# A change to a kernel

A Trainium2 kernel in Tile. Each change is traced through the code before it is run; then its result is given, and at the end why.

## The inputs

From the reference program:

~~~python
kernel_name = 'mk_gnn_resnorm_d4_gnn_r32_0a8a3d'
~~~

The reference program's inputs, by name, type and shape:

~~~text
x: float32 [3125, 256]
src: int32 [50000]
dst: int32 [50000]
edge_attr_10: float32 [50000, 10]
edge_attr_4: float32 [50000, 4]
L0_gnn_w_in: float32 [256, 256]
L0_gnn_b_in: float32 [256]
L0_gnn_ln1_g: float32 [2, 256]
L0_gnn_ln1_b: float32 [2, 256]
L0_gnn_ln2_g: float32 [2, 256]
L0_gnn_ln2_b: float32 [2, 256]
L0_gnn_wq: float32 [2, 256, 256]
L0_gnn_bq: float32 [2, 256]
L0_gnn_wk: float32 [2, 256, 256]
L0_gnn_bk: float32 [2, 256]
L0_gnn_wv: float32 [2, 256, 256]
L0_gnn_bv: float32 [2, 256]
L0_gnn_wo: float32 [2, 256, 256]
L0_gnn_bo: float32 [2, 256]
L0_gnn_w1: float32 [2, 256, 1024]
L0_gnn_b1: float32 [2, 1024]
L0_gnn_w2: float32 [2, 1024, 256]
L0_gnn_b2: float32 [2, 256]
L1_gnn_W: float32 [256, 64]
L1_gnn_Wl: float32 [4, 64]
L1_gnn_Wr: float32 [4, 64]
L1_gnn_b: float32 [64]
L2_gnn_W1: float32 [256, 256]
L2_gnn_b1: float32 [256]
L2_gnn_W2: float32 [256, 256]
L2_gnn_b2: float32 [256]
L2_gnn_a: float32 [1]
L3_gnn_w_00_0: float32 [64, 64]
L3_gnn_w_11_0: float32 [64, 64]
L3_gnn_w_01_1: float32 [64, 64]
L3_gnn_w_10_1: float32 [64, 64]
L3_gnn_fc_w1: float32 [10, 64]
L3_gnn_fc_w2: float32 [64, 1]
~~~

## The kernel

This version passes the check below. Parts that the changes do not touch are left out, as marked.

~~~python
import math
from contextlib import ExitStack
import concourse.bass as bass
import concourse.tile as tile
from concourse import mybir
from concourse.masks import make_identity
F32 = mybir.dt.float32
I32 = mybir.dt.int32
I16 = mybir.dt.int16
BF16 = mybir.dt.bfloat16
AF = mybir.ActivationFunctionType
ALU = mybir.AluOpType
AX = mybir.AxisListType
PSUM = bass.MemoryType.PSUM
DRAM = bass.MemoryType.DRAM
P = 128
D = 256
N = 3125
NN = 25
NP = NN * P
E = 50000
NT = 391
EP = NT * P
G = 5
NC = 16
TC = 25
CE = TC * P
H = 8
DH = D // H
FF = 1024
LAYERS = 2
H1, D1 = 4, 64
# ... lines 33 to 37 left out
NHI, NLO = NP // 64, 64
# ... lines 39 to 41 left out
CAP = S * P
SL = 8
W = 40
ER = 408
EL = ER * P
# ... lines 47 to 54 left out
RS = 1280
FILL = 4, 5
FILLED = 60, 220, NT
PARTS = ((0, 6), (6, 6), (12, 5))
PARTS_L = PARTS[0], (6, 2)
GP = 3
class Order:
    pass
class General:
    def __init__(self, ctx, tc, a, shared):
# ... lines 65 to 67 left out
        self.dram = ctx.enter_context(tc.tile_pool(name="dram", bufs=1, space=DRAM))
# ... lines 69 to 148 left out
            ones = cp.tile([NHI, NLO], F32, name="ones")
# ... lines 150 to 189 left out
            before = cp.tile([P, NT], F32, name="before")
# ... lines 191 to 236 left out
        group = "scatter_" + tag
# ... lines 238 to 247 left out
        o.rows = k.tile([P, NT, width], F32, name="rows_" + tag)
# ... lines 249 to 291 left out
    def sums_table(self, tag, width, fill=None):
# ... lines 293 to 301 left out
    def edge_sums(self, o, table, width, load, mult, extra=None):
        nc, tc = self.nc, self.tc
        to = table[:EP, :].rearrange("(p j) f -> p j f", p=P)
        with tc.tile_pool(name="es", bufs=2) as sp, \
                tc.tile_pool(name="esk", bufs=2, space=PSUM) as pk, \
                tc.tile_pool(name="eso", bufs=3, space=PSUM) as po:
# ... lines 308 to 319 left out
                    acc = po.tile([P, 512], F32, name="acc")
# ... lines 321 to 339 left out
        acc = psum.tile([P, width], F32, name="carry")
# ... lines 341 to 346 left out
        rows = self.dram.tile([NC * TC, P], F32, name="key_rows")
# ... lines 348 to 479 left out
    def attention_block(self, l, h, s_self, tables, o, key_rows):
        nc, tc, a = self.nc, self.tc, self.a
        q_tab, k_tab, v_tab = tables
        scale = 1.0 / math.sqrt(DH)
        W = D + H
        sums = self.sums_table(f"att{l}", W + H, (W, -BIG))
        with ExitStack() as at:
            ep = at.enter_context(tc.tile_pool(name="att2", bufs=1))
# ... lines 488 to 528 left out
        with ExitStack() as at:
# ... lines 530 to 534 left out
            b1 = cp.tile([P, FF // P], F32, name="b1f")
# ... lines 536 to 541 left out
            with tc.tile_pool(name="agg1", bufs=1) as gp, tc.tile_pool(name="agg", bufs=2) as sp, \
# ... lines 543 to 556 left out
                rz = gp.tile([P, NN, H], F32, name="rz")
# ... lines 558 to 580 left out
            with tc.tile_pool(name="ffn", bufs=2) as sp, \
                    tc.tile_pool(name="ffnp", bufs=2, space=PSUM) as pp:
                for t0, n in NODE_GROUPS:
# ... lines 584 to 594 left out
                    hid = sp.tile([P, FF // P, 4 * P], F32, name="hid")
# ... lines 596 to 622 left out
    def layer0(self, h, s_self, tables, o):
        nc, tc = self.nc, self.tc
        key_rows = self.chunk_keys(o)
        for l in range(LAYERS):
            if l:
                tables, _ = self.qkv(l, h, s_self)
# ... lines 629 to 642 left out
    def layer1(self, o):
        nc, tc, a = self.nc, self.tc, self.a
        W = D + H1
# ... lines 646 to 648 left out
        with tc.tile_pool(name="l1w", bufs=1) as cp, tc.tile_pool(name="l1s", bufs=2) as sp, \
# ... lines 650 to 654 left out
            for t in range(NN):
# ... lines 656 to 661 left out
                y_p = pp.tile([P, D1 + 2 * H1], F32, name="y_p")
# ... lines 663 to 691 left out
        with tc.tile_pool(name="l1n1", bufs=1) as cp, tc.tile_pool(name="l1n", bufs=2) as sp, \
# ... lines 693 to 697 left out
            bf = b.rearrange("p h d -> p (h d)")
            mv = cp.tile([P, NN, 2], F32, name="mv_x")
            for t in range(NN):
                res = sp.tile([P, W], F32, name="res1")
                self.node_sums(o, sums, last, t, res, W, sp, pp)
                rz = sp.tile([P, H1], F32, name="rz1")
                nc.vector.tensor_scalar(rz, res[:, D:], 1e-12, None, op0=ALU.max)
                nc.vector.reciprocal(rz, rz)
                y = sp.tile([P, D], F32, name="y1")
# ... lines 707 to 710 left out
                neg = sp.tile([P, D], F32, name="neg")
# ... lines 712 to 732 left out
    def prelu(self, out, y, slope, sp):
        nc = self.nc
        neg = sp.tile([P, D], F32, name="neg2")
        nc.vector.tensor_scalar(neg, y, 0.0, slope, op0=ALU.min, op1=ALU.mult)
        nc.vector.scalar_tensor_tensor(out, y, 0.0, neg, op0=ALU.max, op1=ALU.add)
    def layer2(self, by_src, by_dst):
        nc, tc, a = self.nc, self.tc, self.a
        with tc.tile_pool(name="l2", bufs=1) as lp:
# ... lines 741 to 743 left out
            for n in (1, 2):
# ... lines 745 to 747 left out
                with tc.tile_pool(name="l2w", bufs=1) as cp, tc.tile_pool(name="l2s", bufs=2) as sp, \
                        tc.tile_pool(name="l2p", bufs=2, space=PSUM) as pp:
                    w = self.weight(cp, a[f"L2_gnn_W{n}"], "l2_W")
                    for t in range(NN):
                        xt = self.transposed(pp, sp, src[:, t, :], "xt3")
                        y_p = pp.tile([P, D], F32, name="y2_p")
# ... lines 754 to 785 left out
    def layer3(self, o, out):
        nc, tc, a = self.nc, self.tc, self.a
        M = 64
# ... lines 789 to 791 left out
        with tc.tile_pool(name="l3w", bufs=1) as cp, tc.tile_pool(name="l3s", bufs=2) as sp, \
# ... lines 793 to 802 left out
            for t in range(NN):
# ... lines 804 to 809 left out
                y_p = pp.tile([P, 2, 4, M], F32, name="y3_p")
# ... lines 811 to 848 left out
    def run(self, out):
# ... lines 850 to 852 left out
        with tc.tile_pool(name="h", bufs=1) as hp:
            h = hp.tile([P, NN, D], F32, name="h")
            s_self = hp.tile([P, NN, H], F32, name="s_self")
            with tc.tile_pool(name="ed", bufs=1) as ep:
# ... lines 857 to 874 left out
                tables, scores = self.qkv(0, h, s_self)
# ... lines 876 to 898 left out
class Sorted(General):
# ... lines 900 to 946 left out
        for n, rows, dt in (("d", self.dst_rows, I16), ("s", self.src_rows, I32)):
# ... lines 948 to 952 left out
    def counts(self, k, cp, sp, raw):
# ... lines 954 to 956 left out
        self.put0 = k.tile([P, NT], I32, name="put0")
# ... lines 958 to 965 left out
        nc.vector.scalar_tensor_tensor(code, d, float(NP), src, op0=ALU.mult, op1=ALU.add)
        more = cp.tile([P, NT], BF16, name="more")
        seen = cp.tile([P, NT], BF16, name="seen")
# ... lines 969 to 984 left out
        nc.vector.tensor_scalar(away, seen, 0.0, None, op0=ALU.is_gt)
        pad = cp.tile([P, NT], F32, name="pad")
        nc.vector.tensor_scalar(pad, d, float(NP), None, op0=ALU.is_ge)
        nc.vector.tensor_max(away, away, pad)
        behind = cp.tile([P, NT], F32, name="behind")
        nc.gpsimd.iota(behind, pattern=[[1, NT]], base=NP * NP, channel_multiplier=NT,
                       allow_small_or_imprecise_dtypes=True)
# ... lines 992 to 995 left out
    def clear(self, z, c):
        rows = self.mat[:NP * NP, :].rearrange("(p c) o -> p (c o)", p=P)
# ... lines 998 to 1000 left out
    def zeros(self):
        z = self.keep.tile([P, ZB], BF16, name="zmat")
        self.nc.vector.memset(z, 0.0)
        self.mat = self.dram.tile([NP * NP + EP, 1], BF16, name="mat")
        return z
    def fill(self, put, j, behind=None):
        tc = self.tc
        with tc.issue_after(behind.ins) if behind else ExitStack():
            ins = tc.nc.gpsimd.indirect_dma_start(
                out=self.mat, out_offset=bass.IndirectOffsetOnAxis(ap=put, axis=0),
                in_=self.count[:, j:j + 1], in_offset=None)
        tc.declare_no_dep(ins.ins, group="fill", reason="each place is written once")
        tc.add_to_no_dep_group("fill", ins.ins)
    def load_weights(self, l):
# ... lines 1015 to 1021 left out
        w.b1 = cp.tile([P, FF // P], F32, name="b1f")
# ... lines 1023 to 1039 left out
    def load_qkv(self, l, cp):
# ... lines 1041 to 1055 left out
        def fold(pp):
            rows = cp.tile([P, D // P, P], F32, name="ln_rows")
# ... lines 1058 to 1067 left out
    def layernorm(self, sp, out, src, gain=None, bias=None):
        nc = self.nc
        mv = sp.tile([P, 2], F32, name="mv")
        self.stats(sp, src, mv)
        r = sp.tile([P, 1], F32, name="rstd")
        nc.scalar.activation(r, mv[:, 1:2], AF.Sqrt, bias=self.eps)
        nc.vector.reciprocal(r, r)
        nc.vector.tensor_scalar(out, src, mv[:, 0:1], r, op0=ALU.subtract, op1=ALU.mult)
        if gain is not None:
            nc.vector.tensor_mul(out, out, gain)
            nc.vector.tensor_add(out, out, bias)
    def normalized(self, sp, out, src):
# ... lines 1080 to 1087 left out
        nc.scalar.activation(out, src, AF.Identity, scale=r, bias=m)
    def qkv_tile(self, w, t, h, sp, pp, mp):
        xn = sp.tile([P, D], F32, name="xn")
        self.normalized(sp, xn, h)
        self.qkv_rows(w, t, xn, sp, pp, mp)
    def qkv_rows(self, w, t, xn, sp, pp, mp):
# ... lines 1094 to 1096 left out
        for c0, n in ((0, 2 * D), (2 * D, D)):
            y_p = mp.tile([P, 2 * D], F32, name="mm")
            for k in range(D // P):
                nc.tensor.matmul(y_p[:, :n], xt[:, k, :], w.w[:, k, c0:c0 + n], start=(k == 0), stop=(k == 1))
            nc.vector.tensor_add(y[:, c0:c0 + n], y_p[:, :n], w.b[:, c0:c0 + n])
        nc.sync.dma_start(w.kv[t * P:(t + 1) * P, :], y[:, D:])
        q = sp.tile([P, 3, D], BF16, name="q3")
        self.split(sp, q, y[:, :D])
# ... lines 1105 to 1115 left out
    def project_all(self, w, xs, wi, b, z, sp, ip, pp, mp, beside):
        nc = self.nc
        last = None
        for t in range(NN):
# ... lines 1120 to 1126 left out
            for c in range(2 * t, min(2 * t + 2, NP * NP // P // ZC)):
# ... lines 1128 to 1130 left out
            if last is not None:
                self.qkv_rows(w, t - 1, last, sp, pp, mp)
# ... lines 1133 to 1135 left out
            next(beside, None)
        self.qkv_rows(w, NN - 1, last, sp, pp, mp)
        for t in range(NN - LATE, NN):
            self.edges_of(t)
    def scales(self, sp, mv, n):
        nc = self.nc
        r = sp.tile([P, GP], F32, name="rstd")
        nc.scalar.activation(r[:, :n], mv[:, :n, 1], AF.Sqrt, bias=self.eps)
        yield
        nc.vector.reciprocal(r[:, :n], r[:, :n])
# ... lines 1146 to 1148 left out
    def feed(self, hs, tiles, w, nxt, sp, hp, tp, mp):
        nc, n = self.nc, len(tiles)
        K = range(D // P)
        def turned(out, src):
            t = tp.tile([P, D // P, P], F32, name="xt_p")
            for k in K:
                nc.tensor.transpose(t[:, k, :], src[:, k * P:(k + 1) * P], self.ident)
            nc.scalar.copy(out, t)
# ... lines 1157 to 1159 left out
        r, m = yield from self.scales(sp, mv, n)
        xn = hp.tile([P, GP, D], F32, name="xn3")
        for i in range(n):
            nc.scalar.activation(xn[:, i, :], hs[:, i, :], AF.Identity, scale=r[:, i:i + 1], bias=m[:, i:i + 1])
        yield
        xt = hp.tile([P, D // P, GP, P], F32, name="xt2")
        for i in range(n):
            turned(xt[:, :, i, :], xn[:, i, :])
            yield
        hid = hp.tile([P, FF // P, GP * P], F32, name="hid")
        for f in range(FF // P):
            y_p = mp.tile([P, 2 * D], F32, name="mm")
# ... lines 1172 to 1178 stand in the diff
            x0 = hp.tile([P, GP, D], F32, name="xn3")
            for i, u in enumerate(tiles):
                nc.sync.dma_start(x0[:, i, :], self.a["x"][u * P:(u + 1) * P, :])
        for i, u in enumerate(tiles):
            h = hs[:, i, :]
            nc.vector.tensor_add(h, h, w.b2)
            y_p = mp.tile([P, 2 * D], F32, name="mm")
            for f in range(FF // P):
                nc.tensor.matmul(y_p[:, :D], hid[:, f, i * P:(i + 1) * P], w.w2[:, f, :],
# ... lines 1188 to 1194 stand in the diff
                nc.sync.dma_start(self.h[u * P:(u + 1) * P, :], h)
            self.stats(sp, h, mv[:, i, :])
            yield
        r, m = yield from self.scales(sp, mv, n)
        xn = hp.tile([P, GP, D], F32, name="xn3")
        for i, u in enumerate(tiles):
            nc.scalar.activation(xn[:, i, :], hs[:, i, :], AF.Identity, scale=r[:, i:i + 1], bias=m[:, i:i + 1])
            if nxt is None:
                nc.sync.dma_start(self.h[u * P:(u + 1) * P, :], xn[:, i, :])
        yield
        if nxt is None:
            l1 = self.l1
            for i, u in enumerate(tiles):
                xt = sp.tile([P, D // P, P], F32, name="xt")
                turned(xt, xn[:, i, :])
                yield
                y_p = mp.tile([P, 2 * D], F32, name="mm")
                for k in K:
                    nc.tensor.matmul(y_p[:, :D1 + 2 * H1], xt[:, k, :], l1.w[:, k, :], start=(k == 0), stop=(k == 1))
                yt_p = mp.tile([P, 2 * D], F32, name="mm")
                for k in K:
                    nc.tensor.matmul(yt_p[:D1, :P], l1.w[:, k, :D1], xt[:, k, :], start=(k == 0), stop=(k == 1))
                nc.vector.tensor_copy(l1.xa[:, u, :D1], y_p[:, :D1])
                nc.vector.tensor_copy(l1.er[:, u, :], y_p[:, D1:D1 + 2 * H1])
                yt = sp.tile([D1, P], F32, name="yt")
                nc.scalar.copy(yt, yt_p[:D1, :P])
                nc.sync.dma_start(l1.yt[:, u * P:(u + 1) * P], yt)
                yield
            return
        for i, u in enumerate(tiles):
            xt = sp.tile([P, D // P, P], F32, name="xt")
            turned(xt, xn[:, i, :])
            yield
            y = hp.tile([P, 3 * D], F32, name="qkv")
            for c0, c in ((0, 2 * D), (2 * D, D)):
                y_p = mp.tile([P, 2 * D], F32, name="mm")
                for k in K:
                    nc.tensor.matmul(y_p[:, :c], xt[:, k, :], nxt.w[:, k, c0:c0 + c], start=(k == 0), stop=(k == 1))
                nc.vector.tensor_add(y[:, c0:c0 + c], y_p[:, :c], nxt.b[:, c0:c0 + c])
                if c0 == 0:
                    q = hp.tile([P, 3, D], BF16, name="q3")
                    nc.scalar.copy(q[:, 0, :], y[:, :D])
                yield
# ... lines 1238 to 1240 left out
            nc.scalar.copy(q[:, 1, :], rest)
# ... lines 1242 to 1245 left out
            nc.sync.dma_start(nxt.q[u * P:(u + 1) * P, :], q.rearrange("p a f -> p (a f)"))
            yield
    def attend(self, l, qw):
        tc, a, plain = self.tc, self.a, self.nc
        nc = self.nc = InOrder(tc)
        scale = 1.0 / math.sqrt(DH)
        L, KV = D + H, 2 * D + H
        with ExitStack() as at:
            pool = lambda n, b, **k: at.enter_context(tc.tile_pool(name=n, bufs=b, **k))
            kp, op, ep, sp, hp = pool("kv", 7), pool("ohp", 3), pool("oht", 2), pool("sm", 2), pool("hidp", 1)
# ... lines 1256 to 1267 stand in the diff
                if t < NN and i < len(self.parts_of(t)):
                    s0, n = self.parts_of(t)[i]
                    kv = kp.tile([P, PARTS[0][1], KV], F32, name="kv")
                    for s in range(n):
                        last = self.gather(kv[:, s, :2 * D], qw.kv, self.src[:, t, s0 + s:s0 + s + 1])
                    tiles[t].kv.append(kv)
                    behind_all[0] = last
                    return last
            def start(t):
                if t >= NN:
                    return
                s = tiles[t] = Shared()
# ... lines 1280 to 1282 left out
                s.keys = ep.tile([P, CAP], I16, name="keys", bufs=1)
# ... lines 1284 to 1288 left out
            def members(t):
                if t >= NN:
                    return
                s = tiles[t]
                s.oht = ep.tile([P, CAP], BF16, name="oht")[:, :s.n * P]
# ... lines 1294 to 1297 left out
            def scores(t):
                s = tiles[t]
                s.sc = sp.tile([P, S, H], F32, name="sc")[:, :s.n]
                for i, (h0, hn) in enumerate(self.parts_of(t)):
                    kv = s.kv[i]
                    for s0 in range(0, hn, 2):
                        n = min(2, hn - s0)
                        qe = qp.tile([P, 2, D], F32, name="qe")
                        for u in range(n):
                            for k in range(3):
                                nc.tensor.matmul(qe[:, u, :], s.slots[:, h0 + s0 + u, :], s.q[:, k, :],
                                                 start=(k == 0), stop=(k == 2))
                        nc.vector.tensor_mul(kv[:, s0:s0 + n, :D], kv[:, s0:s0 + n, :D], qe[:, :n, :])
                    nc.vector.tensor_reduce(s.sc[:, h0:h0 + hn, :],
                                            kv[:, :hn, :D].rearrange("p s (h d) -> p s h d", d=DH),
                                            AX.X, ALU.add)
                    if l == 0 and i == 0:
                        before = ep2.tile([P, S, 3 * H], F32, name="te")
                        nc.tensor.matmul(before[:, 0, :1], self.lower, self.deg[:, t:t + 1], start=True, stop=True)
                    if l == 0 and i == 1:
                        nc.vector.tensor_copy(self.row[:, t:t + 1], before[:, 0, :1])
                    pump(1)
                edges = self.scores[t % 2]
                nc.sync.dma_start(edges[:s.n * P, :].rearrange("(p s) h -> p s h", s=s.n), s.sc)
                behind = fetch(t + 1, 0) or behind_all[0]
                for c in range(FILLED[l] + t * FILL[l], FILLED[l] + (t + 1) * FILL[l]):
                    self.fill(self.put0[:, c:c + 1], c, behind)
                s.mine = sp.tile([P, W, H], F32, name="mine")
                behind_all[0] = nc.gpsimd.indirect_dma_start(
                    out=s.mine.rearrange("p w h -> p (w h)"), out_offset=None, in_=edges,
                    in_offset=bass.IndirectOffsetOnAxis(ap=self.row[:, t:t + 1], axis=0))
                s.vt = sp.tile([P, D], F32, name="vt")
                nc.sync.dma_start(s.vt, qw.kv[t * P:(t + 1) * P, D:])
            def maxima(t):
                s = tiles[t]
# ... lines 1333 to 1335 left out
                nc.vector.tensor_add(s.mine, s.mine, pen[:, :, None].to_broadcast([P, W, H]))
# ... lines 1337 to 1352 left out
            def weights(t):
# ... lines 1354 to 1360 left out
                for i, (h0, hn) in enumerate(self.parts_of(t)):
                    oh = op.tile([P, PARTS[0][1], P], F32, name="oh")
                    nc.vector.tensor_tensor(oh[:, :hn], self.iota[:, None, :].to_broadcast([P, hn, P]),
                                            self.key[:, t, h0:h0 + hn, None].to_broadcast([P, hn, P]),
                                            op=ALU.is_equal)
                    s.oh.append(oh)
            def values(t, i):
                s = tiles[t]
                if i >= len(s.kv):
                    return
                h0, hn = self.parts_of(t)[i]
                kv = s.kv[i]
                if i == 0:
                    s.acc = ap.tile([P, L], F32, name="acc")
                v = kv[:, :hn, D:2 * D].rearrange("p s (h d) -> p s h d", d=DH)
                nc.vector.tensor_mul(v, v, kv[:, :hn, 2 * D:, None].to_broadcast([P, hn, H, DH]))
                for u in range(hn):
                    nc.tensor.matmul(s.acc, s.oh[i][:, u, :], kv[:, u, D:], start=(h0 + u == 0), stop=(h0 + u == s.n - 1))
                fetch(t + 2, i + 1) if i + 1 < len(PARTS) else None
            def normal(t):
                s = tiles[t]
                rz = sp.tile([P, H], F32, name="rz")
                nc.vector.tensor_add(rz, s.cs, s.acc[:, D:])
                nc.vector.reciprocal(rz, rz)
                has = sp.tile([P, 1], F32, name="has")
                nc.vector.tensor_scalar(has, self.deg[:, t:t + 1], 0.0, None, op0=ALU.is_gt)
                nc.vector.tensor_scalar(rz, rz, has, None, op0=ALU.mult)
                head = [P, H, DH]
                vh = s.vt.rearrange("p (h d) -> p h d", d=DH)
                nc.vector.tensor_add(s.vt, s.vt, s.acc[:, :D])
                nc.vector.tensor_mul(vh, vh, rz[:, :, None].to_broadcast(head))
            def project(t):
                s = tiles[t]
                y_p = mp.tile([P, 2 * D], F32, name="mm")
                for k in range(D // P):
                    nc.tensor.matmul(y_p[:, :D], s.at[:, k, :], w.wo[:, k, :], start=(k == 0), stop=(k == 1))
                return y_p
            def put(t, y_p):
                s = tiles.pop(t)
                nc.vector.tensor_add(s.h, s.h, w.bo)
                nc.vector.tensor_add(s.h, s.h, y_p[:, :D])
                group.append(t)
                if len(group) == GP or t >= NN - 3:
                    work.append(self.feed(s.hs[:, t % GP + 1 - len(group):], list(group), w, nxt, sp, hp, tp, mp))
                    if t < NN - 2:
                        work.extend(self.radial(sp, mp) for _ in range(2 if t < GP else 1))
                    group.clear()
# ... lines 1408 to 1415 left out
            for t in range(NN + 2):
                p, pp = t - 1, t - 2
                start(t + 1)
                if 0 <= pp < NN:
                    s = tiles[pp]
# ... lines 1421 to 1424 left out
                if t < NN:
                    scores(t)
                    if t == 0:
                        fetch(1, 1)
                        fetch(1, 2)
                        w.fold(mp)
                    if t == 1:
                        nxt.fold(mp) if nxt else self.l1.fold(mp, tp)
                if 0 <= p < NN:
                    maxima(p)
                if 0 <= pp < NN:
                    normal(pp)
                    pump(1)
                    s = tiles[pp]
                    s.at = sp.tile([P, D // P, P], F32, name="xt")
                    t_p = tp.tile([P, D // P, P], F32, name="xt_p")
                    for k in range(D // P):
                        nc.tensor.transpose(t_p[:, k, :], s.vt[:, k * P:(k + 1) * P], self.ident)
                    nc.scalar.copy(s.at, t_p)
                if 0 <= p < NN:
# ... lines 1445 to 1452 stand in the diff
                    if i == 0 and 0 <= pp < NN:
                        put(pp, y_p)
                    pump(2 if l else 3) if t < NN else pump(8)
                if 0 <= p < NN:
                    s = tiles[p]
                    vh = s.vt.rearrange("p (h d) -> p h d", d=DH)
# ... lines 1459 to 1464 stand in the diff
        nc, a = self.nc, self.a
        l1, cp, wp = self.l1, self.k1, self.wp
        l1.w = wp.tile([P, D // P, D1 + 2 * H1], F32, name="l1_w")
        nc.sync.dma_start(l1.w[:, :, :D1], a["L1_gnn_W"].rearrange("(k p) f -> p k f", p=P))
        l1.wr = cp.tile([D1, 2 * H1], F32, name="l1_wr")
        nc.sync.dma_start(l1.wr[:, :H1], a["L1_gnn_Wr"])
        nc.sync.dma_start(l1.wr[:, H1:], a["L1_gnn_Wl"])
        nc.vector.memset(l1.xa[:, :, D1:], 1.0)
        def fold(mp, tp):
            t = tp.tile([P, D // P, P], F32, name="xt_p")
            for k in range(D // P):
                nc.tensor.transpose(t[:D1, k, :], l1.w[:, k, :D1], self.ident)
            wt = wp.tile([D1, D // P, P], F32, name="l1_wt")
            nc.vector.tensor_copy(wt, t[:D1])
            p = mp.tile([P, 2 * D], F32, name="mm")
# ... lines 1480 to 1483 left out
    def layer0(self, qw):
        nc = self.nc
        self.scores = []
        z = self.wp.tile([P, H], F32, name="zs")
        nc.vector.memset(z, 0.0)
        for i in range(2):
            t = self.dram.tile([CAP + P, H], F32, name=f"scores{i}")
            nc.sync.dma_start(t[CAP:, :], z)
            self.scores.append(t)
# ... lines 1493 to 1495 left out
    def split(self, sp, parts, src, name="rest"):
        nc = self.nc
        nc.scalar.copy(parts[:, 0, :], src)
        r = sp.tile([P, parts.shape[-1]], F32, name=name)
        nc.vector.tensor_sub(r, src, parts[:, 0, :])
        nc.scalar.copy(parts[:, 1, :], r)
        nc.vector.tensor_sub(parts[:, 2, :], r, parts[:, 1, :])
    def layer1(self, parts):
        nc, tc, a = self.nc, self.tc, self.a
        A1 = D1 + 1
        mat = self.mat[:NP * NP, :].rearrange("(d s) o -> d (s o)", s=NP)
        with ExitStack() as at:
            pool = lambda n, b, **k: at.enter_context(tc.tile_pool(name=n, bufs=b, **k))
            cp = pool("l1c", 1)
            xe = cp.tile([P, NN, H1, A1], F32, name="xe")
            fe = cp.tile([P, NN, 2 * H1], F32, name="fe")
# ... lines 1512 to 1514 left out
            bf = b.rearrange("p h d -> p (h d)")
            l1 = self.l1
            er, xa = l1.er, l1.xa
            yt = cp.tile([D1, NP], F32, name="yt_s")
            for c in range(0, NP, 5 * P):
                nc.sync.dma_start(yt[:, c:c + 5 * P], l1.yt[:, c:c + 5 * P])
            wlb = cp.tile([D1, H1, P], F32, name="l1_wlb")
            nc.vector.tensor_copy(wlb, l1.wr[:, H1:, None].to_broadcast([D1, H1, P]))
            ones = cp.tile([P, 1], F32, name="l1_one")
            nc.vector.memset(ones, -1.0)
# ... lines 1525 to 1527 left out
            nc.vector.tensor_sub(half, self.ident[:2 * H1, H1:2 * H1], self.ident[:2 * H1, :H1])
            nc.vector.tensor_scalar(half, half, 0.4, None, op0=ALU.mult)
            fr, mid = cp.tile([P, NN, H1], F32, name="fr"), cp.tile([P, H1], F32, name="l1_mid")
            with tc.tile_pool(name="l1f", bufs=1, space=PSUM) as fp:
                top_p = fp.tile([2 * H1, P], F32, name="top_p")
                nc.tensor.transpose(top_p, top, self.ident)
                most = cp.tile([2 * H1, 1], F32, name="l1_most")
                nc.vector.tensor_reduce(most, top_p, AX.X, ALU.max)
                rows = cp.tile([2 * H1, P], F32, name="l1_rows")
                nc.vector.tensor_copy(rows, most.to_broadcast([2 * H1, P]))
                mid_p = fp.tile([P, H1], F32, name="mid_p")
                nc.tensor.matmul(mid_p, rows, half, start=True, stop=True)
# ... lines 1540 to 1542 left out
            for h in range(H1):
                nc.scalar.activation(fr[:, :, h], er[:, :, h], AF.Exp, scale=0.8, bias=mid[:, h:h + 1])
            nc.scalar.activation(fe, er, AF.Exp, scale=0.2)
            for h in range(H1):
                nc.vector.tensor_mul(xe[:, :, h, :], xa, fe[:, :, h:h + 1].to_broadcast([P, NN, A1]))
            lp, ep, mp, op, sp = pool("l1l", 2), pool("l1e", 4), pool("l1m", 4), pool("l1o", 1), pool("l1n", 2)
            ap, pp = pool("l1a", 1, space=PSUM), pool("l1t", 2, space=PSUM)
            def scores(s0, h0):
                el = lp.tile([P, 2, RS], F32, name="el")
                for h in range(2):
                    for c in range(s0, min(s0 + RS, NP), 512):
                        n = min(512, s0 + RS - c, NP - c)
                        e_p = pp.tile([P, 512], F32, name="r_p")
                        nc.tensor.matmul(e_p[:, :n], wlb[:, h0 + h, :], yt[:, c:c + n], start=True, stop=True)
# ... lines 1557 to 1569 stand in the diff
                        for c in range(0, R, 512):
                            acc = ap.tile([A1, 512], F32, name=f"acc{h - h0}_{c}")
                            accs[h, c] = acc
                    el = els.pop()
                    beside = self.edge_weights(sp, pp) if (s0, h0) == blocks[1] else iter(())
                    for t in range(NN):
                        if t == NN // 2 and (s0, h0) != blocks[-1]:
# ... lines 1577 to 1582 stand in the diff
                        nc.sync.dma_start(m[:, :R], mat[t * P:(t + 1) * P, s0:s0 + R])
                        for h in (h0, h0 + 1):
                            e = ep.tile([P, RS], F32, name="e")
                            nc.scalar.activation(e[:, :R], el[:, h - h0, :R], AF.Relu, scale=fr[:, t, h:h + 1],
                                                 bias=ones)
                            nc.vector.scalar_tensor_tensor(e[:, :R], e[:, :R], 1.0, m[:, :R],
                                                           op0=ALU.add, op1=ALU.mult)
                            for c in range(0, R, 512):
# ... lines 1591 to 1623 stand in the diff
        mat = self.mat[:NP * NP, :].rearrange("(d s) o -> d (s o)", s=NP)
        n = CT * P
        chunks = [(c * CT, CT) for c in range(NN // CT)]
        if last:
            alone = mp.tile([P, CT, n], BF16, name="m2t", bufs=3).rearrange("p c (x o) -> p (c x) o", o=P)
            nc.sync.dma_start(alone, mat[:, NP - P:].rearrange("(b p) o -> p b o", p=P))
            chunks[-1:] = [(NN - CT, CT - 1), (NN - 1, 1)]
# ... lines 1631 to 1656 stand in the diff
        nc, tc, a = self.nc, self.tc, self.a
        with ExitStack() as at:
            pool = lambda n, b, **k: at.enter_context(tc.tile_pool(name=n, bufs=b, **k))
            cp, mp, sp = pool("l2c", 1), pool("l2m", 8), pool("l2s", 2)
            ap, pp = pool("l2a", 1, space=PSUM), pool("l2p", 1, space=PSUM)
            slope = self.bcast(cp, a["L2_gnn_a"], 1, "slope")
            ws = [self.weight(cp, a[f"L2_gnn_W{n}"], f"l2_W{n}") for n in (1, 2)]
            bs = [self.bcast(cp, a[f"L2_gnn_b{n}"], D, f"l2_b{n}") for n in (1, 2)]
            mids = cp.tile([P, NN, 3, D], BF16, name="mids")
            num = cp.tile([P, NN, 5], F32, name="num2")
            out_inv = cp.tile([P, NN], F32, name="out_inv")
            def summed(acc, scale):
                y = sp.tile([P, D], F32, name="y2")
                nc.scalar.activation(y, acc[:, :D], AF.Copy, scale=scale)
                nc.vector.scalar_tensor_tensor(y, acc[:, D:], scale, y, op0=ALU.mult, op1=ALU.add)
# ... lines 1672 to 1675 left out
            for n in (0, 1):
                def to_dst(t, acc):
                    y = summed(acc, self.inv[:, t:t + 1])
# ... lines 1679 to 1682 left out
                    self.split(sp, mids[:, t], w_p)
                def to_src(t, acc):
                    y = summed(acc, out_inv[:, t:t + 1])
                    nc.vector.tensor_add(y, y, bs[n])
                    if n == 0:
                        self.prelu(y, y, slope, sp)
                        self.split(sp, parts[:, t], y)
# ... lines 1690 to 1694 left out
                    self.layernorm(sp, x, y)
                    self.l3_row(tab, t, sp)
                self.conv(True, parts, mp, ap, None if n else tally, to_dst)
                if n == 0:
# ... lines 1699 to 1702 left out
                    nc.vector.reciprocal(out_inv, out_inv)
                    nc.vector.tensor_mul(out_inv, out_inv, has)
                self.conv(False, mids, mp, ap, None, to_src, last=(n == 1))
    def load_edge_weights(self, cp):
# ... lines 1707 to 1715 left out
        ew.next = 0
        self.rows = self.dram.tile([EL, 4], F32, name="e_w4")
        self.ew = ew
    def radial(self, sp, mp):
        nc, a, ew, F = self.nc, self.a, self.ew, 64
        b0 = ew.next
        ew.next = b1 = min(b0 + RB, EB)
        if b0 == b1:
            return
        emb = sp.tile([10 * RU, RB, P], F32, name="emb", bufs=1)
        if (RU - 1) * EB + b1 > NT:
            nc.vector.memset(emb, 0.0)
        for u in range(RU):
            n = min(b1 - b0, NT - u * EB - b0)
            if n > 0:
                nc.sync.dma_start(emb[10 * u:10 * (u + 1), :n, :].rearrange("k b e -> k (b e)"),
                                  a["edge_attr_10"][:, (u * EB + b0) * P:(u * EB + b0 + n) * P])
        yield
        for b in range(b0, b1):
            p = mp.tile([P, 2 * D], F32, name="mm")
            nc.tensor.matmul(p[:, :RU * F], emb[:, b - b0, :], ew.w1.rearrange("k u f -> k (u f)"),
                             start=True, stop=True)
            hs = sp.tile([P, RU, F], F32, name="rad_h")
            nc.scalar.activation(hs.rearrange("p u f -> p (u f)"), p[:, :RU * F], AF.Silu,
                                 scale=1.0 / math.sqrt(10.0))
# ... lines 1741 to 1743 left out
    def edge_weights(self, cp, pp):
        nc, a, rows = self.nc, self.a, self.rows
        assert self.ew.next == EB
        z = cp.tile([P, P, 4], F32, name="w4", bufs=1)
        nc.vector.memset(z[:ER - NT], 0.0)
        nc.sync.dma_start(rows[EP:, :].rearrange("(r p) i -> r p i", p=P), z[:ER - NT])
        rad = self.ew.rad.rearrange("p u b -> p (u b)")
        for c in range(LCH):
            n = min(P, NT - c * P)
            attr = cp.tile([P, P, 4], F32, name="attr")
            nc.sync.dma_start(attr[:, :n], a["edge_attr_4"][:, c * P:c * P + n, :])
            nc.vector.tensor_mul(attr[:, :n], attr[:, :n], rad[:, c * P:c * P + n, None].to_broadcast([P, n, 4]))
            tp = pp.tile([P, 2 * D], F32, name="r_p")
            tp = tp.rearrange("p (i e) -> p i e", i=4)
            for i in range(4):
                nc.tensor.transpose(tp[:n, i, :], attr[:, :n, i], self.ident)
            o = cp.tile([P, P, 4], F32, name="w4", bufs=1)
            nc.scalar.copy(o[:n].rearrange("r p i -> r i p"), tp[:n])
            nc.sync.dma_start(rows[c * P * P:(c * P + n) * P, :].rearrange("(r p) i -> r p i", p=P), o[:n])
            yield
# ... lines 1764 to 1770 left out
    def layer3(self, tab, out):
        nc, tc, a = self.nc, self.tc, self.a
        M = 64
# ... lines 1774 to 1832 left out
    def prepare(self, rows, test):
        nc, tc = self.nc, self.tc
        self.h = self.dram.tile([NP, D], F32, name="h")
        with ExitStack() as at:
# ... lines 1837 to 1844 left out
            ip, pp, mp = pool("ina", 1, space=PSUM), pool("inp", 2, space=PSUM), pool("inm", 2, space=PSUM)
# ... lines 1846 to 1852 left out
            beside = self.counts(cp, pool("cn", 1), pool("cn2", 2), raw)
# ... lines 1854 to 1860 left out
    def run(self, ctx, out):
# ... lines 1862 to 1883 left out
        with tc.tile_pool(name="xp", bufs=1) as xp:
            self.x = xp.tile([P, NN, D], F32, name="x")
            with tc.tile_pool(name="parts", bufs=1) as pp:
                parts = pp.tile([P, NN, 3, D], BF16, name="parts")
# ... lines 1888 to 1893 left out
    def tile(self, shape, dtype, name):
        return (self.mm if name == "mm" else self.small).tile(shape, dtype, name=name)
class Gnn:
    def __init__(self, ctx, tc, a):
# ... lines 1898 to 1901 left out
        self.dram = ctx.enter_context(tc.tile_pool(name="edram", bufs=1, space=DRAM))
        self.k = k
        sh.ident = k.tile([P, P], F32, name="ident")
# ... lines 1905 to 1945 left out
    def test(self, pp):
# ... lines 1947 to 1949 left out
        with tc.tile_pool(name="te", bufs=1) as cp:
# ... lines 1951 to 1957 left out
            _, nxt = shifted(1)
            _, far = shifted(W)
            ci, _ = shifted(CAP)
# ... lines 1961 to 1972 left out
            tiles = []
# ... lines 1974 to 1981 left out
            ones = cp.tile([P, 1], F32, name="ones1")
# ... lines 1983 to 2019 left out
        elif name in ("L1_gnn_Wl", "L1_gnn_Wr"):
# ... lines 2021 to 2035 left out
~~~

## The check

Each version is built for the chip and then run in the instruction-level simulator with its race detector on. The run must end, and the outputs must be finite and agree with the reference within bounds. A version can fail by a data race, a semaphore race, a deadlock, NaN or inf, wrong values, a read of memory that it has not written, or a refusal by the build. The simulator fills memory that was never written with NaN and refuses most reads of bytes that still belong to an earlier tile. Tile gives a tile its slot at its first write; tiles of one tag take their slots in the order in which the code first writes them, while other ready work may be reordered; a deadlock over slots is found when the kernel is built.

## Change 1, to the kernel above

~~~diff
--- before.py
+++ after.py
@@ -1172,7 +1172,7 @@
             for k in K:
                 nc.tensor.matmul(y_p[:, :n * P], w.w1[:, k, f * P:(f + 1) * P],
                                  xt[:, k, :n, :].rearrange("p t e -> p (t e)"), start=(k == 0), stop=(k == 1))
-            nc.scalar.activation(hid[:, f, :n * P], y_p[:, :n * P], AF.Gelu, bias=w.b1[:, f:f + 1])
+            self.mark = nc.scalar.activation(hid[:, f, :n * P], y_p[:, :n * P], AF.Gelu, bias=w.b1[:, f:f + 1])
             yield
         mv = sp.tile([P, GP, 2], F32, name="mv3")
         if nxt is None:
@@ -1188,7 +1188,7 @@
                                  start=(f == 0), stop=(f == FF // P - 1))
                 if f == FF // P // 2 - 1:
                     yield
-            nc.vector.tensor_add(h, h, y_p[:, :D])
+            self.mark = nc.vector.tensor_add(h, h, y_p[:, :D])
             if nxt is None:
                 nc.vector.tensor_add(h, h, x0[:, i, :])
             else:
@@ -1256,12 +1256,15 @@
             qp, ap = pool("qe", 2, space=PSUM), pool("acc", 2, space=PSUM)
             ep2, tp = pool("te", 1, space=PSUM), pool("tp", 1, space=PSUM)
             mp = pool("mm", 2, space=PSUM)
-            work, tiles, group, behind_all = [], {}, [], [None]
+            work, tiles, group, behind_all, late = [], {}, [], [None], []
             def pump(n):
                 while work and n:
                     try:
                         next(work[0])
                         n -= 1
+                        for c in late[:2]:
+                            self.fill(self.put0[:, c:c + 1], c, self.mark)
+                        del late[:2]
                     except StopIteration:
                         work.pop(0)
             def fetch(t, i):
@@ -1445,8 +1448,8 @@
                     weights(p)
                 if 0 <= pp < NN:
                     y_p = project(pp)
-                for c in range(FILLED[l] + NN * FILL[l], FILLED[l + 1] if t == NN else 0):
-                    self.fill(self.put0[:, c:c + 1], c, behind_all[0])
+                if t == NN:
+                    late.extend(range(FILLED[l] + NN * FILL[l], FILLED[l + 1]))
                 for i in range(len(PARTS)):
                     if 0 <= p < NN:
                         values(p, i)
@@ -1459,6 +1462,8 @@
                     nc.vector.tensor_mul(vh, vh, s.cs[:, :, None].to_broadcast([P, H, DH]))
                 members(t + 1)
             pump(1000)
+            for c in late:
+                self.fill(self.put0[:, c:c + 1], c, self.mark)
         self.nc = plain
         return nxt
     def load_l1(self):
@@ -1557,13 +1562,37 @@
                         nc.scalar.activation(el[:, h, c - s0:c - s0 + n], e_p[:, :n], AF.Exp, scale=0.8,
                                              bias=low[:, h0 + h:h0 + h + 1])
                 return el
+            def finished(s0, ot):
+                pass
+            for u in range(s0 // P, min(s0 + RS, NP) // P):
+                r_p = pp.tile([P, 512], F32, name="r_p")[:, :H1 * A1].rearrange("p (h d) -> p h d", h=H1)
+                for h in range(H1):
+                    nc.tensor.transpose(r_p[:, h, :], ot[:, h, u * P - s0:(u + 1) * P - s0],
+                                        self.ident[:A1, :A1])
+                rz = sp.tile([P, H1], F32, name="rz1")
+                own = fe[:, u, H1:]
+                nc.vector.tensor_mul(rz, r_p[:, :, D1], own)
+                nc.vector.tensor_scalar(rz, rz, 1e-12, None, op0=ALU.max)
+                nc.vector.reciprocal(rz, rz)
+                nc.vector.tensor_mul(rz, rz, own)
+                y = sp.tile([P, D], F32, name="y1")
+                nc.vector.tensor_mul(y.rearrange("p (h d) -> p h d", d=D1), r_p[:, :, :D1],
+                                     rz[:, :, None].to_broadcast([P, H1, D1]))
+                nc.vector.tensor_add(y, y, bf)
+                neg = sp.tile([P, D], F32, name="neg")
+                nc.vector.tensor_scalar(neg, y, 0.0, None, op0=ALU.min)
+                nc.scalar.activation(neg, neg, AF.Exp)
+                nc.vector.scalar_tensor_tensor(y, y, 0.0, neg, op0=ALU.max, op1=ALU.add)
+                x = self.x[:, u, :]
+                nc.vector.scalar_tensor_tensor(y, y, -1.0, x, op0=ALU.add, op1=ALU.add)
+                self.layernorm(sp, x, y)
+                self.split(sp, parts[:, u], x)
+                yield
+            behind = iter(())
             blocks = [(s0, h0) for s0 in range(0, NP, RS) for h0 in range(0, H1, 2)]
             els = [scores(*blocks[0])]
             for s0 in range(0, NP, RS):
                 R = min(RS, N - s0)
-                ot = op.tile([A1, H1, RS], F32, name="ot")
-                if R < min(RS, NP - s0):
-                    nc.vector.memset(ot[:, :, R:NP - s0], 1.0)
                 for h0 in range(0, H1, 2):
                     accs = {}
                     for h in (h0, h0 + 1):
@@ -1577,6 +1606,8 @@
                             els.append(scores(*blocks[blocks.index((s0, h0)) + 1]))
                         if t % 5 == 2:
                             next(beside, None)
+                        if t % 2 == 1:
+                            next(behind, None)
                         if s0 == h0 == 0:
                             nc.sync.dma_start(self.x[:, t, :], self.h[t * P:(t + 1) * P, :])
                         m = mp.tile([P, RS], BF16, name="m1")
@@ -1591,33 +1622,19 @@
                                 n = min(512, R - c)
                                 nc.tensor.matmul(accs[h, c][:, :n], xe[:, t, h, :], e[:, c:c + n],
                                                  start=(t == 0), stop=(t == NN - 1))
+                    for _ in behind:
+                        pass
+                    if h0 == 0:
+                        ot = op.tile([A1, H1, RS], F32, name="ot")
+                        if R < min(RS, NP - s0):
+                            nc.vector.memset(ot[:, :, R:NP - s0], 1.0)
                     for h in (h0, h0 + 1):
                         for c in range(0, R, 512):
                             n = min(512, R - c)
                             nc.scalar.copy(ot[:, h, c:c + n], accs[h, c][:, :n])
-                for u in range(s0 // P, min(s0 + RS, NP) // P):
-                    r_p = pp.tile([P, 512], F32, name="r_p")[:, :H1 * A1].rearrange("p (h d) -> p h d", h=H1)
-                    for h in range(H1):
-                        nc.tensor.transpose(r_p[:, h, :], ot[:, h, u * P - s0:(u + 1) * P - s0],
-                                            self.ident[:A1, :A1])
-                    rz = sp.tile([P, H1], F32, name="rz1")
-                    own = fe[:, u, H1:]
-                    nc.vector.tensor_mul(rz, r_p[:, :, D1], own)
-                    nc.vector.tensor_scalar(rz, rz, 1e-12, None, op0=ALU.max)
-                    nc.vector.reciprocal(rz, rz)
-                    nc.vector.tensor_mul(rz, rz, own)
-                    y = sp.tile([P, D], F32, name="y1")
-                    nc.vector.tensor_mul(y.rearrange("p (h d) -> p h d", d=D1), r_p[:, :, :D1],
-                                         rz[:, :, None].to_broadcast([P, H1, D1]))
-                    nc.vector.tensor_add(y, y, bf)
-                    neg = sp.tile([P, D], F32, name="neg")
-                    nc.vector.tensor_scalar(neg, y, 0.0, None, op0=ALU.min)
-                    nc.scalar.activation(neg, neg, AF.Exp)
-                    nc.vector.scalar_tensor_tensor(y, y, 0.0, neg, op0=ALU.max, op1=ALU.add)
-                    x = self.x[:, u, :]
-                    nc.vector.scalar_tensor_tensor(y, y, -1.0, x, op0=ALU.add, op1=ALU.add)
-                    self.layernorm(sp, x, y)
-                    self.split(sp, parts[:, u], x)
+                behind = finished(s0, ot)
+            for _ in behind:
+                pass
     def conv(self, turned, parts, mp, ap, seen, done, last=False):
         nc = self.nc
         CT = 5
@@ -1631,26 +1648,30 @@
         for c, (t0, many) in enumerate(chunks):
             accs = []
             for i in range(many):
-                acc = ap.tile([P, 2 * D], F32, name=f"cv{i}")
+                acc = ap.tile([P, 2 * D], F32, name="cv", bufs=6)
                 accs.append(acc)
-            for b in range(NN):
+            for b0 in range(0, NN, CT):
+                rows = range(b0, b0 + CT)
                 if last and t0 == NN - 1:
-                    m = alone[:, b, :]
-                elif not turned:
-                    m = mp.tile([P, n], BF16, name="m2")
-                    nc.sync.dma_start(m[:, :many * P], mat[b * P:(b + 1) * P, t0 * P:(t0 + many) * P])
+                    ms = {b: alone[:, b, :] for b in rows}
+                elif turned:
+                    mt = mp.tile([P, CT, n], BF16, name="m2t", bufs=3)
+                    nc.sync.dma_start_transpose(mt, mat[c * n:(c + 1) * n, b0 * P:b0 * P + n])
+                    ms = {b: mt[:, b - b0, :] for b in rows}
                 else:
-                    if b % CT == 0:
-                        mt = mp.tile([P, CT, n], BF16, name="m2t", bufs=3)
-                        nc.sync.dma_start_transpose(mt, mat[c * n:(c + 1) * n, b * P:b * P + n])
-                    m = mt[:, b % CT, :]
+                    ms = {}
+                    for b in rows:
+                        ms[b] = m = mp.tile([P, n], BF16, name="m2", bufs=12)
+                        nc.sync.dma_start(m[:, :many * P], mat[b * P:(b + 1) * P, t0 * P:(t0 + many) * P])
                 if seen is not None:
-                    seen(m, b, c)
+                    for b in rows:
+                        seen(ms[b], b, c)
                 for i in range(many):
-                    block = m[:, i * P:(i + 1) * P]
-                    nc.tensor.matmul(accs[i], block, parts[:, b, :2, :].rearrange("p a f -> p (a f)"),
-                                     start=(b == 0), stop=False)
-                    nc.tensor.matmul(accs[i][:, :D], block, parts[:, b, 2, :], start=False, stop=(b == NN - 1))
+                    for b in rows:
+                        block = ms[b][:, i * P:(i + 1) * P]
+                        nc.tensor.matmul(accs[i], block, parts[:, b, :2, :].rearrange("p a f -> p (a f)"),
+                                         start=(b == 0), stop=False)
+                        nc.tensor.matmul(accs[i][:, :D], block, parts[:, b, 2, :], start=False, stop=(b == NN - 1))
             for i in range(many):
                 done(t0 + i, accs[i])
     def layer2(self, parts, tab):
~~~

### Trace

**Step 1. Hunks in order.**
- 1172 and 1188: `self.mark` stores the handle of the Gelu activation and of the residual add in `feed`. No buffer changes.
- 1256: new list `late`. `pump` issues up to two `fill` DMAs after each `next(work[0])`, reading `put0` and `count` and writing `mat`.
- 1445: the fills at `t == NN` go into `late` instead of being issued at once.
- 1459: after `pump(1000)`, whatever remains of `late` is filled.
- 1557: in `layer1`, `def finished(s0, ot)` is added, then a loop over `u`, then `behind = iter(())`. The allocation of `ot` is removed from the top of the `s0` loop.
- 1577: `next(behind, None)` on odd `t`.
- 1591: `behind` is drained, `ot` is allocated at `h0 == 0`, the old output loop is removed, and `behind = finished(s0, ot)` is set.
- 1631: in `conv`, five tags `cv{i}` become one tag `cv` with 6 slots. `m2` gets 12 slots (pool default 8). The loops are regrouped into five rows at a time.

**Step 2. Is `self.mark` set before `pump` or the tail uses it?** `late` is filled only at `t == NN` = 25. `put` queues a `feed` whenever `group` reaches `GP` = 3, so the first is queued once `put` has run for node tiles 0 to 2, long before t = 25. Each `feed` runs eight Gelu trips (`FF // P` = 8), and the first sets `mark`. In `pump`, the fills come after a successful `next`, and `late[:2]` is non-empty only from t = 25 on. The name exists by then.

**Step 3. Are all fill columns still issued, once each?** For l = 0: `FILLED[0] + 25*4` = 160 up to 220, which is 60 columns. For l = 1: 220 + 125 = 345 up to 391, which is 46. `for c in late[:2]` iterates a copy and `del late[:2]` then removes those two, so each column is issued once. The tail loop issues the remainder without deleting, and `late` is local to `attend`. The set of columns is unchanged.

**Step 4. Does the edge to `mark` do harm?** `issue_after(behind.ins)` adds an edge only for instructions traced on the engine of `behind.ins`. `mark` belongs to ScalarE or VectorE, while `fill` issues on `gpsimd`. Here, an edge pointing back to the already traced `mark` makes no cycle either way. The data dependency of `fill` on `put0` and `count` is tracked by access. Nothing fails here.

**Step 5. What does `finished` contain?** The added lines are:

`def finished(s0, ot):` at twelve spaces, `pass` at sixteen, then `for u in range(s0 // P, min(s0 + RS, NP) // P):` at twelve spaces again.

The loop has the indentation of the `def` itself, so it is not the body of `finished`. `finished` is an ordinary function that returns None. The loop stands in the body of the enclosing `with ExitStack() as at:` of `layer1`.

**Step 6. Would that loop meet an unbound name?** `s0` and `ot` are assigned later in `layer1` (`for s0 in range(0, NP, RS):`, `ot = op.tile(...)`), so they are locals without a value at that point. If the body ran, `range(s0 // P, ...)` would raise. Whether the body runs depends on the next question.

**Step 7. Where does the `yield` belong?** The loop ends with `self.split(sp, parts[:, u], x)` and then `yield` at sixteen spaces. Its nearest enclosing function is `layer1`, not `finished`. A `yield` anywhere in a function's body makes the whole function a generator. The call `layer1(parts)` therefore creates a generator object and executes no line: no pool, no `el`, no matmul, no `self.split`, no `edge_weights`. The exception of step 6 is then never raised, because the statement is never reached.

**Step 8. Does the caller iterate it?** The call in `run` is in lines 1888 to 1893, which are left out. The passing `layer1` has no `yield` in its printed lines, and its signature returns nothing that is printed as used. The diff does not touch `run`. A plain statement call is what the printed form supports, and it discards the generator. If something did iterate it, step 6's error would stop the build, or, past that, `for _ in behind` over None would.

**Step 9. What is missing afterwards?** `parts = pp.tile([P, NN, 3, D], BF16, name="parts")` is made in `run`. The printed writer before layer 2 is `self.split(sp, parts[:, u], x)` in `layer1`, now not executed. `self.x` is written by `nc.sync.dma_start(self.x[:, t, :], self.h[...])`, also in `layer1`, and by its `layernorm(sp, x, y)`. `self.rows` is written by `edge_weights`, which only `layer1` drives through `beside`.

**Step 10. Who reads first?** `layer2` calls `self.conv(True, parts, mp, ap, ...)` for n = 0. With c = 0, b0 = 0, i = 0, b = 0, it issues `nc.tensor.matmul(accs[i], block, parts[:, b, :2, :]...)`. These bytes have had no write: Tile gives `parts` a slot only at its first write, and the only later printed writer in `layer2` is `self.split(sp, parts[:, t], y)` in `to_src` of n = 0, after that conv. So the tensor engine reads a tile that never received data. This does not depend on any schedule. It is a read of unwritten memory, not merely NaN in the output, because the read is met before its consequence.

**Step 11. `conv` otherwise.** Trips b0 = 0, 5, 10, 15, 20 give rows 0..4 up to 20..24. For each i, `start=(b == 0)` occurs once and `stop=(b == NN - 1)` once. The i-groups interleave only across b0 blocks. The Trainium skill's PSUM page says a `first_mm` clears the whole bank on the written quadrants. Each `cv` tile is [128, 512] fp32 = 2048 bytes, a bank of its own, so group i's start does not clear group i-1. Five live tiles fit in six slots, and five live `m2` tiles fit in twelve. In the last chunk `alone` holds one `m2t` slot of three while `turned` is false, so none is competed for.

**Step 12. PSUM and SBUF growth.** `cv` goes from five banks to six of eight. The tags of `l2p` stand partly in left-out lines, so the total cannot be formed. `m2` grows by 4 × 1280 bytes = 5 KiB per partition, and a total cannot be formed either.

**Step 13. Weighing.** The fill changes and the regrouped `conv` show no fault. The misplaced body of `finished` turns `layer1` into a generator that does nothing, so layer 2 multiplies by `parts` before any write. That is certain on every schedule, given a plain call. A build error ranks second: through the bank total of step 12, a builder check on an unwritten tile, or iteration by an unseen caller. The forecast is a failure by a read of memory never written.

Verdict before the run: it reads memory that it has not written, or goes out of bounds (chance of passing: 2 in 100).

### Result

The version read memory that it had not written, or went out of bounds.

~~~text
RuntimeError: Attempt to read data for sbuf tensor parts_18430 (id: 2079) accessed memory that's potentially conflicting with
  - wqkv_2331 (line 1042, 
~~~

## Trying a fix

Steps 5 to 10 found it: `layer1` is a generator that never runs, so `parts_18430` (id 2079) is read unwritten. Its bytes still count as those of `wqkv_2331`, the earlier tile to which line 1042 belongs; the message is cut there. The row loop must belong to `finished`.

~~~diff
--- before.py
+++ after.py
@@ -1563,7 +1563,5 @@
                                              bias=low[:, h0 + h:h0 + h + 1])
                 return el
-            def finished(s0, ot):
-                pass
-            for u in range(s0 // P, min(s0 + RS, NP) // P):
+            def finish(u, s0, ot):
                 r_p = pp.tile([P, 512], F32, name="r_p")[:, :H1 * A1].rearrange("p (h d) -> p h d", h=H1)
                 for h in range(H1):
@@ -1588,5 +1586,8 @@
                 self.layernorm(sp, x, y)
                 self.split(sp, parts[:, u], x)
-                yield
+            def finished(s0, ot):
+                for u in range(s0 // P, min(s0 + RS, NP) // P):
+                    finish(u, s0, ot)
+                    yield
             behind = iter(())
             blocks = [(s0, h0) for s0 in range(0, NP, RS) for h0 in range(0, H1, 2)]
~~~

`layer1` runs again as a plain function, and `finished` yields after each of 10, 10 and 5 node tiles. Each generator is drained before the single `ot` slot is reused, and the last before the pools close, so all 25 tiles of `parts` are written. The accumulators take 6 PSUM banks and `r_p` 2. The open risk is layer 2, where six `cv` banks leave two for partly unprinted tags; it looks smaller than the evidence for the repair. Chance of passing: 86 in 100.

The patched version passed the check.

The pass confirms the cause: once the loop over `u` and its `yield` belong to `finished`, layer 1 runs and `parts` is written. The patch cures the fault and gives up no part of the change, since the rows are still finished beside the next block. The risk named for `cv` did not show. The pass does not prove any hunk alone, the late fills or the regrouped `conv` for instance, and the patched version was not run on a chip.

## Why change 1 failed

Python's rule decides the case: a `yield` belongs to the nearest enclosing function and makes that whole function a generator, whose call runs none of its body. Before the change the row loop stood inline in `layer1` without a `yield`, so the plain call executed it and every row of `parts` was written before `layer2`. The call in `run` is not printed, but the result shows that it did not iterate the generator: iterated, the body would have stopped the build at the unbound `s0` of step 6. A chip would be harmed too: the code leaves layer 1 out and multiplies by stale bytes.

The trace in hindsight. Steps 5, 7, 9 and 10 decided it, and they hold: the misplaced loop, the owner of the `yield`, the missing writes, the first read in `conv`.

One aside in step 8 is false: past step 6's error, `next(behind, None)` at t = 1 of the second `s0` would meet None before any `for _ in behind` did.

Step 8 rested on the left-out call in `run`; the result settles that doubt, since the build got past it and the read of `parts` failed. Step 12 left the PSUM and SBUF totals open, and step 13 ranked a build error, by the bank total among others, second. The patched version keeps the same `cv` and `m2` lines and passed, so both totals fit.

To carry over. When inline code is moved into a nested generator, check the indentation of its body and which function owns the `yield`: one that falls to the outer function turns that whole function into a generator, whose body runs only if the caller iterates it. Where the caller does not, look for the first reader of what it should have written.
